# A change to a kernel

A Trainium2 kernel in raw Bass. Each change is traced through the code before it is run; then its result is given, and at the end why.

## The inputs

From the reference program:

~~~python
kernel_name = 'mk_hybrid_d1_jaxref_r4_7b079f'
~~~

The reference program's inputs, by name, type and shape:

~~~text
L0_attn_a_hidden_states: float32 [8, 1024, 256]
L0_attn_a_W_share: float32 [256, 16]
L0_attn_a_b_share: float32 [16]
L0_attn_a_Wq: float32 [256, 0]
L0_attn_a_bq: float32 [0]
L0_attn_a_Wk: float32 [256, 0]
L0_attn_a_bk: float32 [0]
L0_attn_a_Wv: float32 [256, 256]
L0_attn_a_bv: float32 [256]
L0_attn_a_Wo: float32 [256, 256]
L0_attn_a_bo: float32 [256]
L0_attn_b_W_kv: float32 [256, 64]
L0_attn_b_g_kv: float32 [64]
L0_attn_b_W_kdec: float32 [64, 256]
L0_attn_b_W_vdec: float32 [64, 256]
L0_attn_b_W_q: float32 [256, 128]
L0_attn_b_W_qdec: float32 [128, 256]
L0_attn_b_W_krope: float32 [256, 512]
L0_attn_b_W_qrope: float32 [128, 512]
L0_attn_b_W_o: float32 [256, 256]
L0_ffn_w_gate: float32 [704, 256]
L0_ffn_w_up: float32 [704, 256]
L0_ffn_w_down: float32 [256, 704]
~~~

## The kernel

This version passes the check below. Parts that the changes do not touch are left out, as marked.

~~~python
import numpy as np
from contextlib import ExitStack
import concourse.bass as bass
from concourse import mybir
from concourse.alu_op_type import AluOpType as ALU
F32 = mybir.dt.float32
F16 = mybir.dt.float16
BF16 = mybir.dt.bfloat16
I32 = mybir.dt.int32
ACT = mybir.ActivationFunctionType
AX = mybir.AxisListType
P = 128
NB, T, C = 8, 1024, 256
NT = T // P
KC = C // P
DS = 16
H, DH, DR = 16, 16, 32
G = 4
RKV, RQ = 64, 128
HID = 704
HH = HID // 2
# ... lines 22 to 32 left out
X_UP, W_UP = 2.0 ** 6, 2.0 ** 8
DOWN = 1.0 / (X_UP * W_UP)
M_CHUNKS = [(qt, c) for qt in range(NT) for c in range(qt // 4 + 1)]
E_CHUNKS = [(kt, c) for kt in range(NT) for c in range(kt // 4, 2)]
NCH = len(E_CHUNKS)
# ... lines 38 to 41 left out
T_UNITS = ([("M", i) for i in range(G * NCH)] + [("N", 0)] + [("E", i) for i in range(G * NCH)] +
           [("O", 0), ("O", 1)])
class Chain:
# ... lines 45 to 51 left out
    def step(self, ins):
        self.go(ins)
        self.wait()
def side_by_side(*programs):
# ... lines 56 to 61 stand in the diff
    for p in programs:
        for t in p:
# ... lines 64 to 80 stand in the diff
        t += 1.0
        if first and k in (1, 5):
            pair.append(t)
# ... lines 84 to 97 stand in the diff
    with ctx:
        def sb(name, shape, dt=F32):
            return ctx.enter_context(nc.sbuf_tensor(name, shape, dt))
        def sem(name):
            return ctx.enter_context(nc.semaphore(name))
        WGU = [sb(n, [P, KC, 2 * HID], F16) for n in ("WGU_hi", "WGU_lo")]
        WD = [sb(n, [P, 6, C], F16) for n in ("WD_hi", "WD_lo")]
        WSH = sb("WSH", [P, KC, P])
        WV = sb("WV", [P, KC, C])
        WO = sb("WO", [P, KC, C])
# ... lines 108 to 121 left out
        BSH = sb("BSH", [P, 1])
# ... lines 123 to 130 left out
        XU = sb("XU", [P, NT, C])
        XV = sb("XV", [P, NT, C])
        XN = sb("XN", [P, NT, C])
        XT2 = sb("XT2", [P, 2, KC * 256])
# ... lines 135 to 140 left out
        CLQ = sb("CLQ", [RKV, T], F16)
        CHK = sb("CHK", [RKV, T], F16)
# ... lines 143 to 151 left out
        RDA = sb("RDA", [P, NT])
# ... lines 153 to 155 left out
        BIG = sb("BIG", [P, 12288])
# ... lines 157 to 159 left out
        PT = BIG[:, 8192:12288].rearrange("p (b s t) -> p b s t", b=2, s=G)
        OTB = BIG[:, 8192:9216]
        RAWG, RAWD = BIG[:, 0:11 * C], BIG[:, 11 * C:11 * C + 2 * HID]
        SC = sb("SC", [P, 6920])
        SH = SC[:, 0:1024]
        MROW = SC[:, 1024:1536].bitcast(F16)
        VA = SC[:, 1536:1536 + NT * 257].rearrange("p (t n) -> p t n", t=NT)
        YA = SC[:, 3592:3848]
        XNF = XN[:, :, :].rearrange("p t n -> p (t n)")
        PA_AT = []
        for kt, c in E_CHUNKS:
# ... lines 171 to 173 left out
        def pa(n):
            kt = E_CHUNKS[n][0]
            at = sum(T - P * k for k in range(kt)) + PA_AT[n][0] - P * kt
            w = PA_AT[n][1] - PA_AT[n][0]
            return PA1[:, at:at + w] if kt < 2 else PA2[:, at - 1920:at - 1920 + w]
# ... lines 179 to 190 left out
        RT = SC[:, 0:2048].rearrange("p (b n) -> p b n", b=4)
        RHI = [SC[:, 3848 + 1024 * i:4360 + 1024 * i].bitcast(F16) for i in range(2)]
        RLO = [SC[:, 4360 + 1024 * i:4872 + 1024 * i].bitcast(F16) for i in range(2)]
        CHI = [SC[:, 5896:6408].bitcast(F16), CHK[:, :]]
        CLO = [CLQ[:, :], SC[:, 6408:6920].bitcast(F16)]
        PS = ctx.enter_context(nc.psum_tensor("PS", [P, 8, 512], F32))
        B5, B6, B7 = PS[:, 5, :], PS[:, 6, :], PS[:, 7, :]
# ... lines 198 to 201 left out
        def psem(name):
            phase_sems.append(sem(name))
            return phase_sems[-1]
# ... lines 205 to 209 left out
        vec_chain = psem("vec_chain")
# ... lines 211 to 217 left out
        xt_psum = psem("xt_psum")
        xt_ready = psem("xt_ready")
        sh_psum = psem("sh_psum")
        sh_ready = psem("sh_ready")
        va_psum = psem("va_psum")
        va_ready = psem("va_ready")
        ones_ready = psem("ones_ready")
        bias_added = psem("bias_added")
# ... lines 226 to 231 left out
        ae_done = psem("ae_done")
        acausal_done = psem("acausal_done")
        apv_psum = psem("apv_psum")
        ya_ready = psem("ya_ready")
        yt_psum = psem("yt_psum")
        yt_ready = psem("yt_ready")
        o_psum = psem("o_psum")
        o_added = psem("o_added")
# ... lines 240 to 248 left out
        d_psum = psem("d_psum")
        d_added = psem("d_added")
# ... lines 251 to 259 left out
        pj_psum = psem("pj_psum")
# ... lines 261 to 266 stand in the diff
        m_done = psem("m_done")
        nm_ready = psem("nm_ready")
        nm_psum = psem("nm_psum")
        mrow_ready = psem("mrow_ready")
        e_psum = psem("e_psum")
        e_done = psem("e_done")
# ... lines 273 to 284 left out
        def weight_tiles(n):
            src = PS[:, n % 2, 0:C]
            if n < 11:
                cols = slice(n * P, (n + 1) * P)
# ... lines 289 to 291 left out
        def spread(ap, nb):
# ... lines 293 to 304 stand in the diff
            return ("ff", args, ff_times(*args[1:])[1] * FF_UNIT)
# ... lines 306 to 314 left out
        def run_phase(eng, p, group, todo, library):
            if "begin" in library:
# ... lines 317 to 323 stand in the diff
                    side.append(library[name](*args, t0, stretch * (FF_UNIT if name == "ff" else 1.0), before))
                t0 += stretch * length
# ... lines 326 to 332 stand in the diff
            phase_end(eng, 0)
            run_phase(eng, 1, None, [ATT_A], library)
            run_phase(eng, 2, None, [feed_forward(XU, ALL, True)], library)
            run_phase(eng, 3, None, [LATENTS, project_group(0, False)], library)
            for n in range(4):
                run_phase(eng, 4 + n, n, tasks(n, False, True), library)
            with eng.Fori(1, NB - 1):
                for n in range(4):
                    run_phase(eng, 8 + n, n, tasks(n, True, True), library)
            for n in range(4):
                run_phase(eng, 12 + n, n, tasks(n, True, False), library)
            run_phase(eng, 16, None, [OUT_B, feed_forward(XV, ALL, True)], library)
        @block.sync
        def _(sp):
# ... lines 347 to 363 left out
            def extras():
                sp.dma_start(QX[32:96, :], CLQ[:, :]).then_inc(extras_in, 16)
                for s in range(G):
                    sp.dma_start(KX[32 + 16 * s:48 + 16 * s, s, :],
                                 CHK[16 * s:16 * s + 16, :]).then_inc(extras_in, 16)
# ... lines 369 to 380 stand in the diff
                                         part[side][16 * s:16 * s + 16, :]).then_inc(stacked, 16)
                            n += 1
                assert n == STACK_DMAS, n
                sp.wait_ge(stacked, 16 * STACK_DMAS)
# ... lines 385 to 440 left out
        def _(pool):
            po = nc.gpsimd
            def prologue():
# ... lines 444 to 456 left out
                for a in range(2):
                    ch.go(po.memset(VB[:, a, :, :, DH:DH + 1], 1.0))
# ... lines 459 to 470 stand in the diff
                                             pattern=[[0, G], [1, P]],
                                             channel_multiplier=-1).then_inc(causal_done, 1)
            def att_a(t0, k, before):
                yield t0 + 12 * k
                pool.wait_ge(xn_ready, NT)
                po.memset(VA[:, :, C:C + 1], 1.0).then_inc(ones_ready, 1)
                po.tensor_tensor(XU[:, :, :], XU[:, :, :], BO[:, :].unsqueeze(1).broadcast_to([P, NT, C]),
# ... lines 478 to 488 stand in the diff
                        yield t0 + k * t
                        pool.wait_ge(xq_ready, i + 1)
                        cols = slice(512 * i, 512 * i + 512)
                        for j in range(2):
                            po.tensor_tensor(blocks(XQP[:, j, cols]), blocks(XQ[:, cols]),
                                             spread(BMX[:, i % 2, 3 + j, :], 32), ALU.mult).then_inc(xq_parts, 1)
                    elif kind == "hpool":
                        yield t0 + k * t
                        pool.wait_ge(hq_ready, i + 1)
                        if i >= 2:
                            pool.wait_ge(ht_psum, i - 1)
                        for j in range(2):
# ... lines 501 to 507 stand in the diff
            tr = nc.tensor.transpose
            def prologue():
# ... lines 510 to 518 left out
                for half in range(2):
                    for k0, m in HCH:
                        pe.wait_ge(w_copied, n - 1)
                        for j in range(2):
                            at = j * HID + half * HH + k0
                            last = tr(PS[0:m, n % 2, j * P:(j + 1) * P], RAWD[:, at:at + m], IDF[:, :])
                        last.then_inc(w_psum, 1)
# ... lines 526 to 541 stand in the diff
                    if diagonal:
                        pe.wait_ge(causal_done, kt + 1)
                    else:
                        pe.wait_ge(e_done, G * (n + 1))
                    for s in range(G):
                        last = mm(PS[32 * s:32 * s + 32, 3 + c, q0 - 512 * c:512], VB[:, g % 2, kt, s, :],
# ... lines 548 to 559 stand in the diff
                        w = k1 - k0
                        last = mm(o[:, 0:w], q[:, s, qt * P:(qt + 1) * P], kk[:, s, k0:k1],
# ... lines 562 to 586 left out
            def transpose_pair(p):
                pe.wait_ge(xn_ready, 2 * p + 2)
                if p >= 1:
                    pe.wait_ge(xt_ready, p)
                for j in range(2):
                    for k in range(KC):
                        at = (2 * p + j) * C + k * P
                        last = tr(B7[:, k * 256 + j * P:k * 256 + (j + 1) * P], XNF[:, at:at + P], IDF[:, :])
                last.then_inc(xt_psum, 1)
            def out_rows(qt, src, w, bank):
                for k in range(KC):
                    last = tr(bank[:, k * P:(k + 1) * P], src[:, k * P:(k + 1) * P], IDF[:, :])
                last.then_inc(yt_psum, 1)
            def out_product(qt, w, bank):
                pe.wait_ge(yt_ready, qt + 1)
                for k in range(KC):
                    last = mm(bank[:, 256:512], YTS[:, qt % 2, k * P:(k + 1) * P], w[:, k, :],
# ... lines 604 to 630 stand in the diff
                        pe.wait_ge(va_ready, 4)
                    if i >= 2:
                        pe.wait_ge(am_done, i - 1)
                    k0, k1, diagonal = m_range(qt, c)
                    w = k1 - k0
                    last = mm(o[:, 0:w], SH[:, qt * P:(qt + 1) * P], SH[:, k0:k1], start=True, stop=not diagonal)
# ... lines 637 to 647 stand in the diff
                        pe.wait_ge(am_done, NCH)
                    if n >= 2:
                        pe.wait_ge(ae_done, n - 1)
# ... lines 651 to 677 stand in the diff
                        yield t0 + qt * k
                        if qt >= 3:
# ... lines 680 to 686 stand in the diff
                def take7():
                    if used7:
                        pe.wait_ge(*used7.pop())
                for t, kind, i in ff_times(tiles, first)[0]:
# ... lines 691 to 728 left out
                    else:
# ... lines 730 to 737 left out
                        last.then_inc(d_psum, 1)
                        used7.append((d_added, i + 1))
            def latents(t0, kf, before):
# ... lines 741 to 747 stand in the diff
                            last = mm(B5[:, t * RKV:(t + 1) * RKV], XTB[:, k, t * P:(t + 1) * P], WKV[:, k, :],
                                      start=(k == 0), stop=(k == KC - 1))
                last.then_inc(kv_psum, 1)
                for half in range(2):
# ... lines 752 to 754 left out
                    for k in range(KC):
                        last = mm(B6, WQ[:, k, :], XTB[:, k, 512 * half:512 * half + 512],
# ... lines 757 to 770 stand in the diff
                yield t0
# ... lines 772 to 775 left out
                for u in range(8):
                    yield t0 + (1 + 1.4 * u) * kf
                    side, c, rope = u // 4, (u % 4) // 2, u % 2 == 0
                    cols = slice(512 * c, 512 * c + 512)
                    if u == 0:
                        pe.wait_ge(vb_ready, 1)
                    if rope:
# ... lines 783 to 787 left out
                        else:
                            for w, o in ((WKR, B5), (WKX, B6)):
                                for k in range(KC):
# ... lines 791 to 797 stand in the diff
            def following(task):
                def run(*args):
                    steps, before = task(*args), args[-1]
# ... lines 801 to 804 left out
                    elif name == "ff":
                        pe.wait_ge(h_ready, 2 * len(of[1]))
                        pe.wait_ge(d_added, len(of[1]))
                    elif name == "latents":
                        pe.wait_ge(kvn_ready, 1)
                        pe.wait_ge(qc_ready, 2)
# ... lines 811 to 817 stand in the diff
                               "ff": following(ff), "latents": following(latents),
                               "project": following(project)}, prologue)
        @block.scalar
        def _(act):
            ac = nc.scalar
            def prologue():
                for n in range(17):
                    act.wait_ge(w_psum, n + 1)
# ... lines 826 to 840 stand in the diff
                        act.wait_ge(pv_done, NCH)
                        for c in range(2):
                            ac.activation(OTB[:, 512 * c:512 * c + 512], PS[:, 3 + c, :],
                                          ACT.Copy).then_inc(ot_ready, 1)
# ... lines 845 to 849 left out
            def copy_yt(qt, bank):
                act.wait_ge(yt_psum, qt + 1)
                if qt >= 2:
                    act.wait_ge(o_psum, qt - 1)
# ... lines 854 to 888 stand in the diff
                        act.wait_ge(xt_psum, i + 1)
                        ac.activation(XQP[:, :, 512 * i:512 * i + 512], B7H.rearrange("p (h n) -> p h n", h=2),
                                      ACT.Copy).then_inc(xt_ready, 1)
# ... lines 892 to 903 left out
            def latents(t0, k, before):
# ... lines 905 to 913 left out
                ac.activation(SQ, B5, ACT.Square).then_inc(sq_ready, 1)
                for half in range(2):
                    yield t0 + (12.5 + half) * k
# ... lines 917 to 923 stand in the diff
            def project(g, beside, t0, k, before):
                yield t0 + 0.5 * k
                act.wait_ge(vb_psum, 1)
                ac.activation(VB[:, g % 2, :, :, 0:DH], B5.rearrange("p (t s d) -> p t s d", s=G, d=DH),
                              ACT.Copy).then_inc(vb_ready, 1)
# ... lines 929 to 935 stand in the diff
                    else:
                        act.wait_ge(pj_psum, u + 1)
                        if beside:
                            act.wait_ge(extras_in, 16 * 5)
                        ac.activation(CHI[side][0:64, cols], B7[0:64, :], ACT.Copy).then_inc(hi_ready, 1)
# ... lines 941 to 943 left out
        def _(dve):
            ve = nc.vector
            chain = [None]
            def step(ins):
                chain[0].step(ins)
# ... lines 949 to 956 left out
            def moments(xb, t0, dt):
                for t in range(NT):
                    yield t0 + dt * t / 12
                    chain[0].go(ve.bn_stats(ST6[:, t, :], xb[:, t, :]))
                yield t0 + dt * 8 / 12
                chain[0].wait()
                for t in range(NT):
                    chain[0].go(ve.bn_aggr(MV[:, t, :], ST6[:, t, :]))
                chain[0].wait()
                yield t0 + dt * 10 / 12
                step(ve.tensor_scalar(S8[:, 0, :], MV[:, :, 1], EPS_LN, None, ALU.add))
                rsqrt(S8[:, 0, :], S8[:, 1, :], S8[:, 2, :])
                ve.scalar_tensor_tensor(S8[:, 3, :], MV[:, :, 0], -1.0, S8[:, 1, :], ALU.mult,
                                        ALU.mult).then_inc(moments_ready, 1)
# ... lines 971 to 990 left out
            def prologue():
# ... lines 992 to 1011 left out
                for n in range(17):
                    dve.wait_ge(w_high, n + 1)
# ... lines 1014 to 1022 stand in the diff
                        dve.wait_ge(m_psum, i + 1)
                        out = NM[:, s, qt:qt + 1] if c == 0 else NM2[:, s, qt - 4:qt - 3]
                        ve.tensor_reduce(out, o[:, 0:k1 - k0], AX.X, ALU.max, negate=True).then_inc(m_done, 1)
# ... lines 1026 to 1031 stand in the diff
                                         DELTA[:, :].unsqueeze(2).broadcast_to([32, NT, P]),
                                         ALU.mult).then_inc(mrow_ready, 1)
                    elif kind == "O":
# ... lines 1035 to 1040 left out
                        ve.tensor_tensor(AO[:, 4 * i:4 * i + 4, 64 * g:64 * g + 64].rearrange("p t (s d) -> p t s d", d=DH),
                                         o4[:, :, :, 0:DH], RD[:, i, :, :].unsqueeze(3).broadcast_to([P, 4, G, DH]),
                                         ALU.mult).then_inc(ao_ready, 1)
            def att_a(t0, k, before):
                if before:
                    yield t0
# ... lines 1047 to 1097 stand in the diff
                        dve.wait_ge(xn_ready, 2 * i + 2)
# ... lines 1099 to 1104 left out
                    elif kind == "h":
# ... lines 1106 to 1118 left out
                        for tt in gen:
# ... lines 1120 to 1166 stand in the diff
                                "latents": latents, "project": project}, prologue)
# ... lines 1168 to 1187 left out
    args = [nc.dram_tensor("in_" + n, a.shape, mybir.dt.from_np(a.dtype), kind="ExternalInput").ap()
            for n, a in arrays.items()]
# ... lines 1190 to 1193 left out
~~~

## The check

Each version is built for the chip and then run in the instruction-level simulator with its race detector on. The run must end, and the outputs must be finite and agree with the reference within bounds. A version can fail by a data race, a semaphore race, a deadlock, NaN or inf, wrong values, a read of memory that it has not written, or a refusal by the build. The simulator fills memory that was never written with NaN and refuses most reads of bytes that still belong to an earlier tile.

## Change 1, to the kernel above

~~~diff
--- before.py
+++ after.py
@@ -56,6 +56,7 @@
     heads = [[next(p, None), p] for p in programs]
     while any(h[0] is not None for h in heads):
         first = min((h for h in heads if h[0] is not None), key=lambda h: h[0])
+        yield first[0]
         first[0] = next(first[1], None)
 def one_after_another(*programs):
     last = 0.0
@@ -64,17 +65,18 @@
             assert t >= last - 1e-6, (p, t, last)
             last = t
             yield t
-T_STEP = 0.8
+T_LENGTH = {"M": 0.8, "N": 3.0, "E": 0.95, "O": 1.5}
+T_TIMES = [sum(T_LENGTH[kind] for kind, _ in T_UNITS[:u]) for u in range(len(T_UNITS) + 1)]
 FF_UNIT = 4.0
 def ff_times(tiles, first):
     ev, n = [], 2 * len(tiles)
     at = {}
     if first:
-        pair = [1.2, 2.2]
-        k0 = 3.6
-        ev += [(0.0, "moments", 0), (0.9, "norm", 0)]
+        pair = [1.7, 2.7]
+        k0 = 4.2
+        ev += [(0.0, "moments", 0), (1.15, "norm", 0)]
     else:
-        k0 = 0.4
+        k0 = 0.8
     t = k0
     for k in range(n):
         at[k] = t
@@ -84,14 +86,14 @@
             t += 1.0
     if first:
         for p in range(4):
-            ev += [(pair[p], "pair", p), (pair[p] + 0.9, "pairpool", p), (pair[p] + 1.2, "xt", p),
-                   (pair[p] + 1.3, "xtcopy", p)]
+            ev += [(pair[p], "pair", p), (pair[p] + 0.9, "pairpool", p), (pair[p] + 1.4, "xt", p),
+                   (pair[p] + 1.5, "xtcopy", p)]
     for k in range(n):
-        ev += [((at[k - 1] + 0.3) if k else k0 - 0.15, "gu", k), ((at[k - 1] + 0.35) if k else k0 - 0.1, "tanh", k),
-               (at[k], "h", k), (at[k] + 0.95, "hpool", k), (at[k] + 1.5, "ht", k), (at[k] + 1.55, "htcopy", k)]
+        ev += [(at[k] - 0.55, "gu", k), (at[k] - 0.3, "tanh", k), (at[k], "h", k), (at[k] + 0.95, "hpool", k),
+               (at[k] + 1.4, "ht", k), (at[k] + 1.5, "htcopy", k)]
         if k % 2:
-            ev += [(at[k] + 1.7, "down", k // 2), (at[k] + 1.95, "add", k // 2)]
-    return sorted(ev), t + 2.0
+            ev += [(at[k] + 1.75, "down", k // 2), (at[k] + 2.2, "add", k // 2)]
+    return sorted(ev), t + 1.4
 def build(nc, x, wsh, bsh, wv, bv, wo, bo, wkv, gkv, wkd, wvd, wq, wqd, wkr, wqr, wob, wg, wu, wd,
           cosT, sinT, delta8, sel4, y):
     ctx = ExitStack()
@@ -261,6 +263,7 @@
         rope_ready = psem("rope_ready")
         hi_ready = psem("hi_ready")
         lo_ready = psem("lo_ready")
+        rlo_ready = psem("rlo_ready")
         stacked = psem("stacked")
         extras_in = psem("extras_in")
         m_psum = psem("m_psum")
@@ -293,12 +296,10 @@
             return ap.unsqueeze(2).broadcast_to([P, nb, BLK])
         def blocks(ap):
             return ap.rearrange("p (b j) -> p b j", j=BLK)
-        def ring(u):
-            return PS[:, u % 3, :]
-        def t_times(t0=0.0):
-            return [t0 + T_STEP * u for u in range(len(T_UNITS))]
+        def ring(kind, i):
+            return PS[:, i % (5 if kind == "M" else 3), :]
         ALL, HALF1, HALF2 = tuple(range(8)), (0, 1, 2, 3), (4, 5, 6, 7)
-        OUT_B, LATENTS, ATT_A = ("out_b", (), 9.5), ("latents", (), 21.0), ("att_a", (), 57.0)
+        OUT_B, LATENTS, ATT_A = ("out_b", (), 10.5), ("latents", (), 24.0), ("att_a", (), 62.0)
         def project_group(g, beside=True):
             return ("project", (g, beside), 14.5)
         def feed_forward(*args):
@@ -317,7 +318,7 @@
                 library["begin"]()
             stretch = 1.0
             if group is not None and todo:
-                stretch = len(T_UNITS) * T_STEP / sum(length for _, _, length in todo)
+                stretch = T_TIMES[-1] / sum(length for _, _, length in todo)
             side, t0, before = [], 0.0, None
             for name, args, length in todo:
                 if name in library:
@@ -326,7 +327,8 @@
                 before = (name, args)
             main = [library["attend"](group, any(n == "out_b" for n, *_ in todo))] \
                 if group is not None and "attend" in library else []
-            side_by_side(*main, one_after_another(*side))
+            for _ in side_by_side(*main, one_after_another(*side)):
+                pass
             phase_end(eng, p)
         def whole_program(eng, library, prologue):
             prologue()
@@ -369,12 +371,13 @@
             def stack(g):
                 n = 0
                 for side, dst in ((0, QS[g % 2]), (1, KS[g % 2])):
-                    sp.wait_ge(lo_ready, 4 * (side + 1))
+                    sp.wait_ge(rlo_ready, 2 * (side + 1))
                     for j, part in enumerate((RHI, RHI, RLO) if side == 0 else (RHI, RLO, RHI)):
                         for s in range(G):
                             sp.dma_start(dst[32 * j:32 * j + 32, s, :],
                                          part[side][32 * s:32 * s + 32, :]).then_inc(stacked, 16)
                             n += 1
+                    sp.wait_ge(lo_ready, 2 * (side + 1))
                     for s in range(G):
                         for j, part in enumerate((CHI, CHI) if side == 0 else (CHI, CLO)):
                             sp.dma_start(dst[96 + 16 * j:112 + 16 * j, s, :],
@@ -459,12 +462,11 @@
                 ch.wait()
                 po.memset(NM2[:, :, :], 0.0).then_inc(consts, 1)
             def attend(g, _):
-                tt, n = t_times(), 0
                 for u, (kind, i) in enumerate(T_UNITS):
                     if kind == "E" and i % G == G - 1:
                         ch = i // G
                         if e_range(*E_CHUNKS[ch])[2]:
-                            yield tt[u] + 0.3
+                            yield T_TIMES[u] + 0.6
                             pool.wait_ge(e_done, i + 1)
                             blk = PT[:, ch % 2, :, 0:P]
                             po.affine_select(out=blk, in_=blk, compare_op=ALU.is_ge, fill=0.0, base=0,
@@ -478,11 +480,18 @@
                                  ALU.add).then_inc(bias_added, 1)
                 for n, (kt, c) in enumerate(E_CHUNKS):
                     if e_range(kt, c)[2]:
-                        yield t0 + (28.0 + 0.9 * n) * k
+                        yield t0 + (30.4 + 0.9 * n) * k
                         pool.wait_ge(ae_done, n + 1)
                         blk = pa(n)[:, 0:P]
                         po.affine_select(out=blk, in_=blk, compare_op=ALU.is_ge, fill=0.0, base=0,
                                          pattern=[[1, P]], channel_multiplier=-1).then_inc(acausal_done, 1)
+            def project(g, beside, t0, k, before):
+                for n in range(4):
+                    side, cols = n // 2, slice(512 * (n % 2), 512 * (n % 2) + 512)
+                    yield t0 + (2.8 * n + 3.8) * k
+                    pool.wait_ge(hi_ready, 2 * n + 1)
+                    po.tensor_tensor(RLO[side][:, cols], RT[:, 2 * (n % 2), :], RHI[side][:, cols],
+                                     ALU.subtract).then_inc(rlo_ready, 1)
             def ff(xb, tiles, first, t0, k, before):
                 for t, kind, i in ff_times(tiles, first)[0]:
                     if kind == "pairpool":
@@ -501,7 +510,7 @@
                             po.tensor_tensor(blocks(HQ[:, i % 2, j, 0:HH]), blocks(HV),
                                              spread(BMH[:, i % 2, 3 + j, :], HH // BLK),
                                              ALU.mult).then_inc(hq_parts, 1)
-            whole_program(pool, {"attend": attend, "att_a": att_a, "ff": ff}, prologue)
+            whole_program(pool, {"attend": attend, "att_a": att_a, "ff": ff, "project": project}, prologue)
         @block.tensor
         def _(pe):
             mm = nc.tensor.matmul
@@ -526,16 +535,11 @@
                         n += 1
             def attend(g, _):
                 q, kk = QS[g % 2], KS[g % 2]
-                def free(u):
-                    if u < 3:
-                        return
-                    kind, i = T_UNITS[u - 3]
-                    if kind == "M":
-                        pe.wait_ge(m_done, i + 1)
-                    elif kind == "E":
-                        pe.wait_ge(e_done, i + 1)
-                    elif kind == "N":
-                        pe.wait_ge(mrow_ready, 1)
+                def free(kind, i):
+                    if kind == "M" and i >= 5:
+                        pe.wait_ge(m_done, i - 4)
+                    elif kind == "E" and i >= 3:
+                        pe.wait_ge(e_done, i - 2)
                 def values(n):
                     kt, c = E_CHUNKS[n]
                     q0, q1, diagonal = e_range(kt, c)
@@ -548,12 +552,12 @@
                                   PT[:, n % 2, s, 0:q1 - q0], start=(kt == 0), stop=(kt == 4 * c + 3),
                                   tile_position=(0, 32 * s))
                     last.then_inc(pv_done, 1)
-                for u, (t, (kind, i)) in enumerate(zip(t_times(), T_UNITS)):
+                for t, (kind, i) in zip(T_TIMES, T_UNITS):
                     yield t
                     if kind == "O" and i == 0:
                         values(NCH - 1)
-                    free(u)
-                    o = ring(u)
+                    free(kind, i)
+                    o = ring(kind, i)
                     if kind == "M":
                         s, (qt, c) = i // NCH, M_CHUNKS[i % NCH]
                         k0, k1, diagonal = m_range(qt, c)
@@ -604,27 +608,56 @@
                               start=(k == 0), stop=(k == KC - 1))
                 last.then_inc(o_psum, 1)
             def att_a(t0, kf, before):
-                for p in range(4):
-                    yield t0 + (5 + 2 * p) * kf
-                    transpose_pair(p)
-                    yield t0 + (5.6 + 2 * p) * kf
-                    pe.wait_ge(xt_ready, p + 1)
-                    xt = XT2[:, p % 2, :]
-                    if p >= 1:
-                        pe.wait_ge(sh_ready, p)
-                    for k in range(KC):
-                        last = mm(B5[:, 0:256], WSH[:, k, :], xt[:, k * 256:(k + 1) * 256],
-                                  start=(k == 0), stop=(k == KC - 1))
-                    last.then_inc(sh_psum, 1)
-                    if p >= 1:
-                        pe.wait_ge(va_ready, p)
-                    for j in range(2):
+                def transposes():
+                    for p in range(4):
+                        yield t0 + (5 + 2 * p) * kf
+                        transpose_pair(p)
+                def products():
+                    for p in range(4):
+                        yield t0 + (7.4 + 2 * p) * kf
+                        pe.wait_ge(xt_ready, p + 1)
+                        xt = XT2[:, p % 2, :]
+                        if p >= 1:
+                            pe.wait_ge(sh_ready, p)
                         for k in range(KC):
-                            last = mm(B6[:, j * C:(j + 1) * C], xt[:, k * 256 + j * P:k * 256 + (j + 1) * P],
-                                      WV[:, k, :], start=(k == 0), stop=(k == KC - 1))
-                    last.then_inc(va_psum, 1)
+                            last = mm(B5[:, 0:256], WSH[:, k, :], xt[:, k * 256:(k + 1) * 256],
+                                      start=(k == 0), stop=(k == KC - 1))
+                        last.then_inc(sh_psum, 1)
+                        if p >= 1:
+                            pe.wait_ge(va_ready, p)
+                        for j in range(2):
+                            for k in range(KC):
+                                last = mm(B6[:, j * C:(j + 1) * C], xt[:, k * 256 + j * P:k * 256 + (j + 1) * P],
+                                          WV[:, k, :], start=(k == 0), stop=(k == KC - 1))
+                        last.then_inc(va_psum, 1)
+                def values():
+                    for qt in range(NT):
+                        yield t0 + (42 + 2 * qt) * kf
+                        o = PS[:, 5 + qt % 2, :]
+                        if qt == 0:
+                            pe.wait_ge(ae_done, NCH)
+                            pe.wait_ge(acausal_done, NT)
+                            pe.wait_ge(ones_ready, 1)
+                        if qt >= 2:
+                            pe.wait_ge(ya_ready, qt - 1)
+                        for kt in range(qt + 1):
+                            n = E_CHUNKS.index((kt, qt // 4))
+                            at = qt * P - PA_AT[n][0]
+                            last = mm(o[:, 0:C + 1], pa(n)[:, at:at + P], VA[:, kt, :],
+                                      start=(kt == 0), stop=(kt == qt))
+                        last.then_inc(apv_psum, 1)
+                def outputs():
+                    for qt in range(NT):
+                        yield t0 + (44.4 + 2 * qt) * kf
+                        pe.wait_ge(ya_ready, qt + 1)
+                        if qt >= 1:
+                            pe.wait_ge(o_added, qt)
+                        out_rows(qt, YA, WO, B7)
+                        yield t0 + (45.2 + 2 * qt) * kf
+                        out_product(qt, WO, B7)
+                yield from side_by_side(transposes(), products())
                 for i, (qt, c) in enumerate(M_CHUNKS):
-                    yield t0 + (14 + 0.9 * i) * kf
+                    yield t0 + (15.6 + 0.9 * i) * kf
                     o = PS[:, 5 + i % 2, :]
                     if i == 0:
                         pe.wait_ge(sh_ready, 4)
@@ -637,11 +670,11 @@
                     if diagonal:
                         last = mm(o[:, w - P:w], IDB[:, :], TRI[:, :], start=False, stop=True)
                     last.then_inc(am_psum, 1)
-                yield t0 + 25.5 * kf
+                yield t0 + 27.5 * kf
                 pe.wait_ge(anm_ready, 1)
                 tr(B7[0:8, 0:P], NMA[:, 0, :], IDF[:, :]).then_inc(anm_psum, 1)
                 for n, (kt, c) in enumerate(E_CHUNKS):
-                    yield t0 + (27.5 + 0.9 * n) * kf
+                    yield t0 + (29.5 + 0.9 * n) * kf
                     o = PS[:, 5 + n % 2, :]
                     if n == 0:
                         pe.wait_ge(amrow_ready, 1)
@@ -651,27 +684,7 @@
                     q0, q1, _ = e_range(kt, c)
                     mm(o[:, 0:q1 - q0], SH[:, kt * P:(kt + 1) * P], SH[:, q0:q1], start=True, stop=False)
                     mm(o[:, 0:q1 - q0], ONE8[:, :], MROW[:, q0:q1], start=False, stop=True).then_inc(ae_psum, 1)
-                for qt in range(NT):
-                    yield t0 + (40 + 2 * qt) * kf
-                    o = PS[:, 5 + qt % 2, :]
-                    if qt == 0:
-                        pe.wait_ge(ae_done, NCH)
-                        pe.wait_ge(acausal_done, NT)
-                        pe.wait_ge(ones_ready, 1)
-                    if qt >= 2:
-                        pe.wait_ge(ya_ready, qt - 1)
-                    for kt in range(qt + 1):
-                        n = E_CHUNKS.index((kt, qt // 4))
-                        at = qt * P - PA_AT[n][0]
-                        last = mm(o[:, 0:C + 1], pa(n)[:, at:at + P], VA[:, kt, :], start=(kt == 0), stop=(kt == qt))
-                    last.then_inc(apv_psum, 1)
-                    yield t0 + (41.1 + 2 * qt) * kf
-                    pe.wait_ge(ya_ready, qt + 1)
-                    if qt >= 1:
-                        pe.wait_ge(o_added, qt)
-                    out_rows(qt, YA, WO, B7)
-                    yield t0 + (41.5 + 2 * qt) * kf
-                    out_product(qt, WO, B7)
+                yield from side_by_side(values(), outputs())
             def out_b(t0, k, before):
                 for qt in range(NT + 1):
                     if qt < NT:
@@ -680,7 +693,7 @@
                             pe.wait_ge(o_added, qt - 2)
                         out_rows(qt, AO[:, qt, :], WOB, PS[:, 5 + qt % 3, :])
                     if qt >= 1:
-                        yield t0 + (qt + 0.1) * k
+                        yield t0 + (qt + 0.3) * k
                         out_product(qt - 1, WOB, PS[:, 5 + (qt - 1) % 3, :])
             def ff(xb, tiles, first, t0, kf, before):
                 used7 = []
@@ -741,7 +754,7 @@
                 for p in range(4):
                     yield t0 + (5 + 1.5 * p) * kf
                     transpose_pair(p)
-                    yield t0 + (5.7 + 1.5 * p) * kf
+                    yield t0 + (6.2 + 1.5 * p) * kf
                     pe.wait_ge(xt_ready, p + 1)
                     for t in (2 * p, 2 * p + 1):
                         for k in range(KC):
@@ -757,14 +770,14 @@
                                   start=(k == 0), stop=(k == KC - 1))
                     last.then_inc(qc_psum, 1)
                 for half in range(2):
-                    yield t0 + (18 + half) * kf
+                    yield t0 + (19 + 2 * half) * kf
                     pe.wait_ge(kvn_ready, 1)
                     if half:
                         pe.wait_ge(kvt_ready, 1)
                     for j in range(4):
                         last = tr(B7[0:RKV, j * P:(j + 1) * P], KVN[:, 4 * half + j, :], IDF[:, :])
                     last.then_inc(kvt_psum, 1)
-                yield t0 + 20 * kf
+                yield t0 + 23 * kf
                 pe.wait_ge(kvt_ready, 2)
                 pe.wait_ge(qc_ready, 2)
             def project(g, beside, t0, kf, before):
@@ -791,7 +804,7 @@
                                     last = mm(o, w[:, k, g, :], XTB[:, k, cols], start=(k == 0), stop=(k == KC - 1))
                     else:
                         if u >= 3:
-                            pe.wait_ge(lo_ready, u - 1)
+                            pe.wait_ge(lo_ready, u // 2)
                         w, latent = (WQD, QC) if side == 0 else (WKD, KVT)
                         last = mm(B7[0:64, :], w[:, 64 * g:64 * g + 64], latent[:, cols], start=True, stop=True)
                     last.then_inc(pj_psum, 1)
@@ -811,7 +824,7 @@
                         pe.wait_ge(kvt_ready, 2)
                     elif name == "project":
                         pe.wait_ge(rope_ready, 4)
-                        pe.wait_ge(lo_ready, 8)
+                        pe.wait_ge(lo_ready, 4)
                     yield from steps
                 return run
             whole_program(pe, {"attend": attend, "att_a": following(att_a), "out_b": following(out_b),
@@ -826,15 +839,15 @@
                     hi, lo, src = weight_tiles(n)
                     ac.activation(hi, src, ACT.Copy, scale=W_UP).then_inc(w_high, 1)
             def attend(g, _):
-                for u, (t, (kind, i)) in enumerate(zip(t_times(), T_UNITS)):
+                for t, (kind, i) in zip(T_TIMES, T_UNITS):
                     if kind == "E":
-                        yield t + 0.05
+                        yield t + 0.3
                         n, s = i // G, i % G
                         q0, q1, _ = e_range(*E_CHUNKS[n])
                         act.wait_ge(e_psum, i + 1)
                         if s == 0 and n >= 2:
                             act.wait_ge(pv_done, n - 1)
-                        ac.activation(PT[:, n % 2, s, 0:q1 - q0], ring(u)[:, 0:q1 - q0], ACT.Exp,
+                        ac.activation(PT[:, n % 2, s, 0:q1 - q0], ring(kind, i)[:, 0:q1 - q0], ACT.Exp,
                                       scale=SCALE_B).then_inc(e_done, 1)
                     elif kind == "O" and i == 0:
                         yield t + 0.05
@@ -854,35 +867,43 @@
                 ac.activation(YTS[:, qt % 2, :], bank[:, 0:C], ACT.Copy).then_inc(yt_ready, 1)
             def att_a(t0, k, before):
                 yield t0 + 4.5 * k
+                if before:
+                    act.wait_ge(rlo_ready, 4)
                 normalise(XU)
-                for p in range(4):
-                    yield t0 + (5.3 + 2 * p) * k
-                    act.wait_ge(xt_psum, p + 1)
-                    if p >= 2:
-                        act.wait_ge(va_psum, p - 1)
-                    ac.activation(XT2[:, p % 2, :], B7, ACT.Copy).then_inc(xt_ready, 1)
-                    yield t0 + (6.0 + 2 * p) * k
-                    act.wait_ge(sh_psum, p + 1)
-                    ac.activation(SH[:, 256 * p:256 * p + 256], B5[:, 0:256], ACT.Identity,
-                                  bias=BSH[:, 0:1]).then_inc(sh_ready, 1)
+                def transposed():
+                    for p in range(4):
+                        yield t0 + (5.6 + 2 * p) * k
+                        act.wait_ge(xt_psum, p + 1)
+                        if p >= 2:
+                            act.wait_ge(va_psum, p - 1)
+                        ac.activation(XT2[:, p % 2, :], B7, ACT.Copy).then_inc(xt_ready, 1)
+                def shared():
+                    for p in range(4):
+                        yield t0 + (8.2 + 2 * p) * k
+                        act.wait_ge(sh_psum, p + 1)
+                        ac.activation(SH[:, 256 * p:256 * p + 256], B5[:, 0:256], ACT.Identity,
+                                      bias=BSH[:, 0:1]).then_inc(sh_ready, 1)
+                yield from side_by_side(transposed(), shared())
                 for n, (kt, c) in enumerate(E_CHUNKS):
-                    yield t0 + (27.7 + 0.9 * n) * k
+                    yield t0 + (29.9 + 0.9 * n) * k
                     q0, q1, _ = e_range(kt, c)
                     act.wait_ge(ae_psum, n + 1)
                     if n == 0 and before:
                         act.wait_ge(stacked, 16 * STACK_DMAS)
                     ac.activation(pa(n), PS[:, 5 + n % 2, 0:q1 - q0], ACT.Exp, scale=SCALE_A).then_inc(ae_done, 1)
                 for qt in range(NT):
-                    yield t0 + (41.3 + 2 * qt) * k
+                    yield t0 + (44.6 + 2 * qt) * k
                     copy_yt(qt, B7)
             def out_b(t0, k, before):
                 for qt in range(NT):
-                    yield t0 + (qt + 0.05) * k
+                    yield t0 + (qt + 0.4) * k
                     copy_yt(qt, PS[:, 5 + qt % 3, :])
             def ff(xb, tiles, first, t0, k, before):
                 for t, kind, i in ff_times(tiles, first)[0]:
                     if kind == "norm":
                         yield t0 + k * t
+                        if before and before[0] == "project":
+                            act.wait_ge(rlo_ready, 4)
                         normalise(xb)
                     elif kind == "xtcopy":
                         yield t0 + k * t
@@ -917,7 +938,7 @@
                     act.wait_ge(qc_psum, half + 1)
                     ac.activation(QC[:, 512 * half:512 * half + 512], B6, ACT.Copy).then_inc(qc_ready, 1)
                 for half in range(2):
-                    yield t0 + (18.5 + half) * k
+                    yield t0 + (20 + 2 * half) * k
                     act.wait_ge(kvt_psum, half + 1)
                     ac.activation(KVT[0:RKV, 512 * half:512 * half + 512], B7[0:RKV, :],
                                   ACT.Copy, scale=GKV[0:RKV, 0:1]).then_inc(kvt_ready, 1)
@@ -929,7 +950,7 @@
                 for u in range(8):
                     side, c, rope = u // 4, (u % 4) // 2, u % 2 == 0
                     cols = slice(512 * c, 512 * c + 512)
-                    yield t0 + (1 + 1.4 * u + (1.3 if rope else 0.4)) * k
+                    yield t0 + (1 + 1.4 * u + (2.2 if rope else 1.2)) * k
                     if rope:
                         act.wait_ge(rope_ready, u // 2 + 1)
                         ac.activation(RHI[side][:, cols], RT[:, 2 * (u // 2 % 2), :], ACT.Copy).then_inc(hi_ready, 1)
@@ -1014,9 +1035,9 @@
                     hi, lo, src = weight_tiles(n)
                     ve.scalar_tensor_tensor(lo, src, W_UP, hi, ALU.mult, ALU.subtract).then_inc(w_copied, 1)
             def attend(g, after_out):
-                for u, (t, (kind, i)) in enumerate(zip(t_times(), T_UNITS)):
-                    o = ring(u)
-                    yield t + 0.05
+                for t, (kind, i) in zip(T_TIMES, T_UNITS):
+                    o = ring(kind, i)
+                    yield t + (0.2 if kind == "M" else 0.5)
                     if kind == "M":
                         s, (qt, c) = i // NCH, M_CHUNKS[i % NCH]
                         k0, k1, _ = m_range(qt, c)
@@ -1026,6 +1047,7 @@
                     elif kind == "N":
                         dve.wait_ge(m_done, G * NCH)
                         ve.tensor_tensor(NM[:, :, 4:8], NM[:, :, 4:8], NM2[:, :, :], ALU.min).then_inc(nm_ready, 1)
+                        yield t + 1.2
                         dve.wait_ge(nm_psum, 1)
                         ve.tensor_tensor(QX[0:32, :].rearrange("p (j n) -> p j n", j=NT),
                                          o[0:32, 0:P].unsqueeze(1).broadcast_to([32, NT, P]),
@@ -1047,51 +1069,64 @@
                     dve.wait_ge(loaded, 16)
                 yield from moments(XU, t0, 4 * k)
                 for p in range(4):
-                    yield t0 + (6.5 + 2 * p) * k
+                    yield t0 + (8.4 + 2 * p) * k
                     dve.wait_ge(va_psum, p + 1)
                     ve.tensor_tensor(VA[:, 2 * p:2 * p + 2, 0:C], B6.rearrange("p (t n) -> p t n", t=2),
                                      BV[:, :].unsqueeze(1).broadcast_to([P, 2, C]), ALU.add).then_inc(va_ready, 1)
                 for i, (qt, c) in enumerate(M_CHUNKS):
-                    yield t0 + (14.3 + 0.9 * i) * k
+                    yield t0 + (16.0 + 0.9 * i) * k
                     dve.wait_ge(am_psum, i + 1)
                     k0, k1, _ = m_range(qt, c)
                     ve.tensor_reduce(NMA[:, c, qt:qt + 1], PS[:, 5 + i % 2, 0:k1 - k0], AX.X, ALU.max,
                                      negate=True).then_inc(am_done, 1)
-                yield t0 + 25.3 * k
+                yield t0 + 27 * k
                 dve.wait_ge(am_done, NCH)
                 ve.tensor_tensor(NMA[:, 0, 4:8], NMA[:, 0, 4:8], NMA[:, 1, 4:8], ALU.min).then_inc(anm_ready, 1)
-                yield t0 + 26 * k
+                yield t0 + 28.3 * k
                 dve.wait_ge(anm_psum, 1)
                 step(ve.memset(MROW, 0.0))
                 ve.tensor_tensor(MROW[0:8, :].rearrange("p (j n) -> p j n", j=NT),
                                  B7[0:8, 0:P].unsqueeze(1).broadcast_to([8, NT, P]),
                                  DELTA[0:8, :].unsqueeze(2).broadcast_to([8, NT, P]),
                                  ALU.mult).then_inc(amrow_ready, 1)
-                for qt in range(NT):
-                    yield t0 + (40.8 + 2 * qt) * k
-                    o = PS[:, 5 + qt % 2, :]
-                    dve.wait_ge(apv_psum, qt + 1)
-                    step(ve.reciprocal(RDA[:, qt:qt + 1], o[:, C:C + 1]))
-                    if qt >= 1:
-                        dve.wait_ge(yt_psum, qt)
-                    ve.tensor_scalar(YA, o[:, 0:C], RDA[:, qt:qt + 1], None, ALU.mult).then_inc(ya_ready, 1)
-                    yield t0 + (41.8 + 2 * qt) * k
-                    dve.wait_ge(o_psum, qt + 1)
-                    if qt == 0:
-                        dve.wait_ge(bias_added, 1)
-                    ve.tensor_tensor(XU[:, qt, :], XU[:, qt, :], B7[:, 256:512], ALU.add).then_inc(o_added, 1)
+                def normalised():
+                    for qt in range(NT):
+                        yield t0 + (43.3 + 2 * qt) * k
+                        o = PS[:, 5 + qt % 2, :]
+                        dve.wait_ge(apv_psum, qt + 1)
+                        step(ve.reciprocal(RDA[:, qt:qt + 1], o[:, C:C + 1]))
+                        if qt >= 1:
+                            dve.wait_ge(yt_psum, qt)
+                        ve.tensor_scalar(YA, o[:, 0:C], RDA[:, qt:qt + 1], None, ALU.mult).then_inc(ya_ready, 1)
+                def added():
+                    for qt in range(NT):
+                        yield t0 + (46 + 2 * qt) * k
+                        dve.wait_ge(o_psum, qt + 1)
+                        if qt == 0:
+                            dve.wait_ge(bias_added, 1)
+                        ve.tensor_tensor(XU[:, qt, :], XU[:, qt, :], B7[:, 256:512], ALU.add).then_inc(o_added, 1)
+                yield from side_by_side(normalised(), added())
             def out_b(t0, k, before):
                 for qt in range(NT):
-                    yield t0 + (qt + 1.2) * k
+                    yield t0 + (qt + 1.8) * k
                     dve.wait_ge(o_psum, qt + 1)
                     ve.tensor_tensor(XV[:, qt, :], XV[:, qt, :], PS[:, 5 + qt % 3, 256:512], ALU.add)\
                       .then_inc(o_added, 1)
-            def ff(xb, tiles, first, t0, k, before):
+            def ff(*args):
+                return side_by_side(ff_chains(*args), ff_adds(*args))
+            def ff_adds(xb, tiles, first, t0, k, before):
+                for t, kind, i in ff_times(tiles, first)[0]:
+                    if kind == "add":
+                        yield t0 + k * t
+                        dve.wait_ge(d_psum, i + 1)
+                        ve.scalar_tensor_tensor(xb[:, tiles[i], :], B7[:, 0:C], DOWN, xb[:, tiles[i], :],
+                                                ALU.mult, ALU.add).then_inc(d_added, 1)
+            def ff_chains(xb, tiles, first, t0, k, before):
                 for t, kind, i in ff_times(tiles, first)[0]:
                     if kind == "moments":
                         if xb is XV:
                             dve.wait_ge(o_added, NT)
-                        yield from moments(xb, t0 + k * t, 0.85 * k)
+                        yield from moments(xb, t0 + k * t, 1.0 * k)
                     elif kind == "pair":
                         cols = slice(512 * i, 512 * i + 512)
                         yield t0 + k * t
@@ -1120,47 +1155,42 @@
                             yield tt
                             if tt > t0 + k * (t + 0.26 + 0.7 * 0.8) and i >= 1:
                                 dve.wait_ge(hq_parts, 2 * i)
-                    elif kind == "add":
-                        yield t0 + k * t
-                        dve.wait_ge(d_psum, i + 1)
-                        ve.scalar_tensor_tensor(xb[:, tiles[i], :], B7[:, 0:C], DOWN, xb[:, tiles[i], :],
-                                                ALU.mult, ALU.add).then_inc(d_added, 1)
             def latents(t0, k, before):
+                if before:
+                    yield t0
+                    dve.wait_ge(d_added, len(before[1][1]))
                 yield from moments(XU, t0, 4 * k)
-                yield t0 + 13.5 * k
+                yield t0 + 14.5 * k
                 dve.wait_ge(sq_ready, 1)
                 step(ve.tensor_reduce(S8[:, 4, :], SQ.rearrange("p (t n) -> p t n", t=NT), AX.X, ALU.add))
-                yield t0 + 14.5 * k
+                yield t0 + 15.5 * k
                 step(ve.tensor_scalar(S8[:, 4, :], S8[:, 4, :], 1.0 / RKV, EPS_RMS, ALU.mult, ALU.add))
                 rsqrt(S8[:, 4, :], S8[:, 5, :], S8[:, 6, :])
                 ve.tensor_tensor(KVN, B5.rearrange("p (t n) -> p t n", t=NT),
                                  S8[:, 5, :].unsqueeze(2).broadcast_to([P, NT, RKV]), ALU.mult).then_inc(kvn_ready, 1)
             def project(g, beside, t0, k, before):
-                for u in range(9):
-                    if u < 8 and u % 2 == 0:
-                        c = (u % 4) // 2
+                def ropes():
+                    for n in range(4):
+                        c = n % 2
                         cols = slice(512 * c, 512 * c + 512)
-                        a, b2 = RT[:, 2 * (u // 2 % 2), :], RT[:, 2 * (u // 2 % 2) + 1, :]
-                        yield t0 + (1 + 1.4 * u + 0.3) * k
-                        dve.wait_ge(pj_psum, u + 1)
-                        if u >= 4:
-                            dve.wait_ge(lo_ready, u - 3)
+                        a, b2 = RT[:, 2 * (n % 2), :], RT[:, 2 * (n % 2) + 1, :]
+                        yield t0 + (2.8 * n + 1.8) * k
+                        dve.wait_ge(pj_psum, 2 * n + 1)
+                        if n >= 2:
+                            dve.wait_ge(rlo_ready, n - 1)
                         chain[0].go(ve.tensor_tensor(a, B5, COS[:, cols], ALU.mult))
-                        yield t0 + (1 + 1.4 * u + 0.6) * k
+                        yield t0 + (2.8 * n + 2.2) * k
                         step(ve.tensor_tensor(b2, B6, SIN[:, cols], ALU.mult))
-                        yield t0 + (1 + 1.4 * u + 0.9) * k
+                        yield t0 + (2.8 * n + 2.6) * k
                         ve.tensor_tensor(a, a, b2, ALU.add).then_inc(rope_ready, 1)
-                    if u >= 1:
-                        v = u - 1
-                        side, c, rope = v // 4, (v % 4) // 2, v % 2 == 0
-                        cols = slice(512 * c, 512 * c + 512)
-                        yield t0 + (1 + 1.4 * v + (1.8 if rope else 2.35)) * k
-                        dve.wait_ge(hi_ready, v + 1)
-                        if rope:
-                            full, hi, lo = RT[:, 2 * (v // 2 % 2), :], RHI[side][:, cols], RLO[side][:, cols]
-                        else:
-                            full, hi, lo = B7[0:64, :], CHI[side][0:64, cols], CLO[side][0:64, cols]
-                        ve.tensor_tensor(lo, full, hi, ALU.subtract).then_inc(lo_ready, 1)
+                def content_low():
+                    for n in range(4):
+                        side, cols = n // 2, slice(512 * (n % 2), 512 * (n % 2) + 512)
+                        yield t0 + (2.8 * n + 4.3) * k
+                        dve.wait_ge(hi_ready, 2 * n + 2)
+                        ve.tensor_tensor(CLO[side][0:64, cols], B7[0:64, :], CHI[side][0:64, cols],
+                                         ALU.subtract).then_inc(lo_ready, 1)
+                yield from side_by_side(ropes(), content_low())
             def begin():
                 chain[0] = Chain(dve, vec_chain)
             whole_program(dve, {"begin": begin, "attend": attend, "att_a": att_a, "out_b": out_b, "ff": ff,
~~~

### Trace

1. Hunks in order.
- `side_by_side` becomes a generator yielding the earliest head.
- `T_STEP` gives way to `T_LENGTH`/`T_TIMES`; `ff_times` is retimed.
- New semaphore `rlo_ready`.
- `ring(kind, i)`: five PSUM banks for M, three otherwise. Task lengths and stretch change, and the generator is drained in `run_phase`.
- `stack` waits `rlo_ready`, then `lo_ready`.
- Pool gets retimed masks and a `project` writing `RLO`.
- PE: `free`, `att_a` split in pieces, `out_b`, `latents`, and `lo_ready` thresholds.
- ACT: retimed, with two `rlo_ready` waits.
- DVE: retimed; `ff` splits off its adds, `latents` waits `d_added`, and `project` loses the rope low part.

2. Does the generator still run every step? Heads are primed, the minimum time is yielded, and then that head is advanced. Nested use sees the same sequence. `run_phase` drains it with `for _ in ...: pass`, so nothing is left unrun. The assertion in `one_after_another` needs nondecreasing times, and each split piece is nondecreasing, so the merge is too. Closed.

3. Ring banks. `NCH` is 4·2+4 = 12, so M has 48 units.
- M0..M4 use banks 0..4. M5 reuses bank 0 and waits `m_done` 1, which is M0. M47 uses bank 2 and waits `m_done` 43, which is M42, also bank 2.
- Banks 3 and 4 also hold P·V sums. `values(0)` waits `e_done` or `causal_done`. E depends on the N result, and DVE makes `nm_ready` only after `m_done` 48, so all M reads are over. The PE waits inside N and E are left out; their data dependences existed before.
- E3 waits `e_done` 1; E47 (bank 2) waits 45, which is E44 in bank 2.

4. O units have no case in `free`. O0 takes bank 0, last read as E45; O1 takes bank 1, last read as E46. Does anything order these? `values(NCH - 1)` runs first. Chunk (7,1) is diagonal, so it waits `causal_done` 8, and Pool's eighth increment follows `pool.wait_ge(e_done, 48)`. All exponentials are finished. N writes bank 0 after the M reads. DVE, ACT and PE all use the same `ring(kind, i)`. Closed.

5. The new Pool write. `RLO = RT - RHI` waits `hi_ready` 2n+1. ACT's increment number 2n+1 is the rope copy for n, itself after `rope_ready` n+1. So n=0 waits 1, n=3 waits 7: both inputs are written. The operands are all SBUF, as the Trainium skill's GPSIMD reference requires, since that engine has no PSUM port. The content part reads `B7` and stays on DVE.

6. RT reuse. DVE n=2 rewrites slots 0 and 1 after `rlo_ready` 1, which covers n=0's subtraction and, through it, ACT's copy. n=3 waits 2. `B7`: PE u=3 waits `lo_ready` 1, u=5 waits 2, u=7 waits 3, each the immediately preceding content subtraction. Total `lo_ready` is 4, matching `following`. `stack` takes side 0 at `rlo_ready` 2 and `lo_ready` 2, side 1 at 4 and 4, so no threshold is unreachable.

7. RT occupies SC 0:2048, overlapping `SH`, `MROW` and part of `VA`. Could `att_a` overwrite it under Pool's read? ACT waits `rlo_ready` 4 before `normalise(XU)`. Then `xn_ready` orders PE's transposes, `va_psum` orders DVE's `VA` write, and Pool's ones memset waits `xn_ready` too. `if before` already carried a `stacked` wait, so a project exists in that phase. The `ff` case tests the name explicitly.

8. Is the project order free of cycles? Times modulo 2.8n:
- PE rope 1.0, DVE 1.8/2.2/2.6, ACT 3.2, Pool 3.8.
- PE content 2.4, ACT 3.6, DVE 4.3.
- PE's next content at 5.2 follows 4.3; the next rope at 3.8 follows 2.6.

Last is 12.7, below 14.5.

9. `att_a` order.
- Transposes 5+2p, copies 5.6+2p, products 7.4+2p, SH 8.2+2p, VA 8.4+2p. ACT's copy p=2 at 9.6 waits `va_psum` 1 from 7.4, protecting XT2 slot 0.
- M ends 25.5/25.9; 27, 27.5, 28.3 precede E at 29.5. Masks end 40.3, before 42.
- Values 42+2qt, YA 43.3, rows 44.4, copy 44.6, product 45.2, add 46. Rows for qt=1 at 46.4 wait `o_added` 1 from 46. YA for qt=1 at 45.3 waits `yt_psum` 1 from 44.4.

`out_b` runs 0, 0.4, 1.3, 1.8 per qt, and rows qt=3 wait for the add at 1.8. Closed.

10. `ff` and `latents`. Relative to `at[k]`: gu -0.55, tanh -0.3, h 0, hpool 0.95, ht 1.4, copy 1.5, down 1.75, add 2.2; the next ht is at 2.4. For pair 2, xt falls at `at[1]+2.4`, after add 0 at +2.2. The last add is `t+1.2`, under `t+1.4`. Latents go 14.5, 15.5, 19, 20, 21, 22, 23. DVE waits `d_added`, covering the adds before moments reads XU. `before[1][1]` needs an ff predecessor; the task lists are left out.

11. N unit. If PE waits `nm_ready` at t=38.4 while DVE supplies it at 38.9, could DVE first wait on a PE side event inside that window? The tightest direct PE-to-DVE gap is M in `att_a`, 0.4 times the stretch; others are 0.5 or more. For project plus `att_a`, stretch is 90/76.5=1.176, a gap of 0.47. M events fall at 35.41+1.059i, hence 37.53 and 38.58, and the latter's DVE read is at about 39.05, after 38.9. No cycle there; other task mixes cannot be formed.

12. Weighing: no printed line opens a fault. The riskiest new access is Pool's read of RT against later SC writers, closed by `rlo_ready` n-1 in DVE and `act.wait_ge(rlo_ready, 4)`. What remains is the N window and the unseen task order, which would show as a deadlock or a build-time error. The forecast is a pass.

Verdict before the run: it passes the check (chance of passing: 80 in 100).

### Result

The version passed the check.

## Why change 1 passed

A near version failed with a data race:

~~~text
RaceCondition: Single-core race (core 0)
READ(XU) without proper synchronization with prior op WRITE(XU) which is DVE instruction #1091, but this READ is only synchronized with DVE instructions through #1090.
Prior Instruction I-15210 : DVE TensorScalarPtr wait:S[d_psum]>=4 out=[dt.float32@XU_set+1792:[[2048, 128], [1, 256]]] in=[dt.float32@PS_set+3584:[[4096, 128], [1, 256]], 0.00006103515625, dt.float32@XU_set+1792:[[2048, 128], [1, 256]]] op0=AluOpType.mult reverse0=False op1=AluOpType.add reverse1=False apply_transpose=False is_tensor_scalar_addr=False is_scalar_tensor_tensor=True is_tensor_tensor_scan=False negate_second_output=False  update:S[d_added]++1
[cut]
~~~

From that version to this one:

~~~diff
--- before.py
+++ after.py
@@ -1157,4 +1157,7 @@
                                 dve.wait_ge(hq_parts, 2 * i)
             def latents(t0, k, before):
+                if before:
+                    yield t0
+                    dve.wait_ge(d_added, len(before[1][1]))
                 yield from moments(XU, t0, 4 * k)
                 yield t0 + 14.5 * k
~~~

The weakest place is the last feed-forward add before `latents`. `ff` is now `side_by_side(ff_chains(*args), ff_adds(*args))`. The final add comes at t + 1.2 of a task that ends at t + 1.4. `moments(XU, ...)` then begins with `bn_stats` on the same queue.

`dve.wait_ge(d_added, len(before[1][1]))` closes it. With a half set of tiles it waits for 4, the final add's increment.

The near version lacks these three lines. Its message names DVE instruction #1091, waiting `d_psum` >= 4 and writing XU at offset 1792 = 7·256, which is tile 7. A READ(XU) was synchronized only through #1090. The reader is not named; likely it is a `bn_stats` in `moments`.

The earlier kernel had no such printed wait. There the add ended 1.05 units before the task's end (4.2 before stretch), against 0.2 (0.8) now. M's bank reuse also lagged three units of 0.8, against five now. Likely an `attend` wait on PE, reached through a later DVE increment, covered the add there (not run as a separate test).

The deciding rule comes from the message and agrees with the Trainium skill's VectorE page, where DRAIN does not make a same-engine read-after-write safe. That page also says one intervening DVE op removed the staleness, so harm on a chip is not shown.

The trace in hindsight. The forecast was right. Step 10 reached the decisive line, "DVE waits d_added, covering the adds before moments reads XU", but did not ask what happens without it or tie it to the split and the shorter tail. Step 12 called Pool's RT read the riskiest access instead; the near version shows that the XU read was at risk.

Steps 3, 10 and 11 rest partly on left-out lines: the waits inside N and E, and the task lists. Step 7's "so a project exists in that phase" is a guess. The pass settles, for the simulator, step 11's N-window deadlock doubt and step 10's doubt over what precedes `latents`.

To carry over. When a retiming shortens the gap between a task's last in-place write and the next task's read on the same engine, check for an explicit wait on that write's own increment, because an incidental wait between them may have gone.
